# A change to a kernel

A Trainium2 kernel in raw Bass. Each change is traced through the code before it is run; then its result is given, and at the end why.

## The inputs

The reference program's inputs, by name, type and shape:

~~~text
L0_attn_x: float32 [4, 1024, 128]
L0_attn_Wq: float32 [128, 128]
L0_attn_Wk: float32 [128, 128]
L0_attn_Wv: float32 [128, 128]
L0_attn_Wo: float32 [128, 128]
L0_attn_alpha: float32 [1]
L0_ffn_router_w: float32 [64, 128]
L0_ffn_w_gate: float32 [64, 128, 96]
L0_ffn_w_up: float32 [64, 128, 96]
L0_ffn_w_down: float32 [64, 96, 128]
L0_ffn_ws_gate_up: float32 [128, 192]
L0_ffn_ws_down: float32 [96, 128]
~~~

## The kernel

This version passes the check below. Parts that the changes do not touch are left out, as marked.

~~~python
from contextlib import ExitStack
import numpy as np
import concourse.bass as bass
from concourse import mybir
F32 = mybir.dt.float32
BF16 = mybir.dt.bfloat16
I32 = mybir.dt.int32
ALU = mybir.AluOpType
ACT = mybir.ActivationFunctionType
AXX = mybir.AxisListType.X
P = 128
B, S, D = 4, 1024, 128
T = B * S
H, HD = 16, 8
E, TOPK, F = 64, 8, 96
SLOTS = 64
ATT_EPS = 1e-5
LN_EPS = 1e-5
TILES = T // P
CH = 512
NCH = T // CH
NPART = 3
GH = 4
QT = S // P
TRIPS = B * H // (2 * GH)
PROD = NPART * NPART * HD
NORM_K = PROD
NORM_Q = 96
# ... lines 29 to 33 left out
def ge(eng, sem, value):
    if isinstance(value, int) and value <= 0:
        return
    eng.wait_ge(sem, value)
def wait_apart(eng, sem, value, passed):
    ge(eng, sem, value)
    eng.sem_inc(passed, 1)
# ... lines 41 to 48 left out
STEPS = step_list()
NS = len(STEPS)
NT = 2 * NS
ROUTE = 19
# ... lines 53 to 58 left out
            work[n].append((i, (i + 1) * a // len(at), (i + 1) * (a + 1) // len(at)))
    return [sorted(w, reverse=True) for w in work]
VALUES = value_work()
HALF_END = [max(n for n in range(NS) if any(w[0] == i for w in VALUES[n])) for i in (QT // 2, 0)]
def program(nc, x, wq, wqs, wk, wks, wv, wo, alpha, rwt, wgu, wdn, wsgu, wsdn, consts, rope, out):
    with ExitStack() as ctx:
        def sb(name, shape, dt=F32, c=ctx):
            return c.enter_context(nc.sbuf_tensor(name, shape, dt))
        def ps(name, shape, c):
# ... lines 68 to 75 stand in the diff
        att_d = nc.dram_tensor("att_d", [TRIPS, 2, GH * HD, S], F32, kind="Internal").ap()
        ident = sb("ident", [P, P])
        identb = sb("identb", [P, P], BF16)
        mask_d = sb("mask_d", [P, P], BF16)
        mask_t = sb("mask_t", [P, P], BF16)
        cst = sb("cst", [P, consts.shape[1]])
        scale = sb("scale", [P, 1])
        v_all = sb("v_all", [P, TRIPS, QT, 64])
        idx64 = sb("idx64", [SLOTS, E], I32)
        idxp = sb("idxp", [P, E // 2], I32)
        q_d = sb("q_d", [P, 2, GH, S], BF16)
        q_s = sb("q_s", [P, 2, GH, S], BF16)
        k_t = sb("k_t", [P, 2, GH, S], BF16)
        C_MD, C_MT, C_NB, C_TV, C_SI = 128, 256, 384, 416, 448
        with ExitStack() as pc:
            x_all = sb("x_all", [P, TILES, D], F32, pc)
            w_q = sb("w_q", [P, D], F32, pc)
            w_qs = sb("w_qs", [P, D], F32, pc)
            w_k = sb("w_k", [P, D], F32, pc)
            w_ks = sb("w_ks", [P, D], F32, pc)
            w_v = sb("w_v", [P, D], F32, pc)
            w_r = sb("w_r", [P, E], F32, pc)
            tabs = sb("tabs", [P, 2, S], F32, pc)
# ... lines 99 to 102 left out
            al = sb("al", [P, 1], F32, pc)
            xn = sb("xn", [P, 2, 4, D], F32, pc)
            xT = sb("xT", [P, 2, CH], F32, pc)
# ... lines 106 to 109 left out
            sq = sb("sq", [P, 2, CH], F32, pc)
            parts = sb("parts", [P, 2, 2, NPART, CH], BF16, pc)
            nf = sb("nf", [64, CH], F32, pc)
            nres = sb("nres", [64, CH], F32, pc)
            nparts = sb("nparts", [64, 2, NPART, CH], BF16, pc)
            nmax = sb("nmax", [P, 4], F32, pc)
            pe_ = sb("pexp", [P, 4, E], F32, pc)
# ... lines 117 to 122 left out
            selv = sb("selv", [P, 2, 2, E], F32, pc)
            selT = sb("selT", [P, T // 2], F32, pc)
            cand = sb("cand", [P, SLOTS], F32, pc)
            both = sb("both", [E, 2 * SLOTS], F32, pc)
            topv = sb("topv", [E, SLOTS], F32, pc)
            tvc = sb("tvc", [SLOTS, E], F32, pc)
            emp = sb("emp", [SLOTS, E], F32, pc)
            tok = sb("tok", [SLOTS, E], F32, pc)
            with ExitStack() as pp:
                psT = ps("psT", [P, CH], pp)
                psL = ps("psL", [P, CH], pp)
# ... lines 134 to 151 stand in the diff
                    for r in range(0, T + DUMMY, step * P):
                        k = min(step, (T + DUMMY - r) // P)
                        if k:
                            sp.dma_start(routed[r:r + k * P, :].rearrange("(p n) d -> p (n d)", p=P),
                                         zero[:, 0:k * D]).then_inc(s["zero_out"], 16)
# ... lines 157 to 241 stand in the diff
                        for i in range(4):
# ... lines 243 to 329 stand in the diff
                            dve.wait_ge(s["stat"], TILES)
                        nc.vector.bn_aggr(mv[:, n, :], st6[:, n, :]).then_inc(s["stat"], 1)
# ... lines 332 to 372 stand in the diff
                        for i in range(4):
                            mark(nc.vector.match_replace(mr[:, i, :], top8[:, i, :], pe_[:, i, :], -1.0))
                        mark(nc.vector.reduce_sum(wsum[:], top8[:], AXX))
# ... lines 376 to 414 stand in the diff
                        done(nc.vector.match_replace(selT[:], m, selT[:], 0.0))
                    done(nc.vector.tensor_copy(both[:, 0:SLOTS], cand[0:E, :]))
                    done(nc.vector.tensor_copy(both[:, SLOTS:2 * SLOTS], cand[E:P, :]))
                    for r in range(SLOTS // 8):
                        m = topv[:, 8 * r:8 * r + 8]
# ... lines 420 to 437 stand in the diff
                      xT_d=xT_d, att_d=att_d)
        attend(nc, shared, wgu, wdn)
        output(nc, shared, x, wo, wsgu, wsdn, out)
def attend(nc, m, wgu, wdn):
    with ExitStack() as ctx:
        def sb(name, shape, dt=F32):
            return ctx.enter_context(nc.sbuf_tensor(name, shape, dt))
        def ps(name, shape):
            return ctx.enter_context(nc.psum_tensor(name, shape, F32))
        q_d, q_s, k_t = m["q_d"], m["q_s"], m["k_t"]
# ... lines 448 to 463 left out
        gidx = sb("gidx", [P, 2, 1], I32)
        sidx = sb("sidx", [SLOTS, 2, 2], I32)
        ps_d = ps("ps_d", [P, S])
        ps_s = ps("ps_s", [P, S])
        ps_t = ps("ps_t", [P, S])
        ps_o = ps("ps_o", [P, CH])
        ps_m = ps("ps_m", [P, CH])
        names = ("ld0 ld1 d_ready s_ready ln_done r_ready z_done m_done u_ready t_ready p_done pv_done "
                 "o_turned o_step o_out o_stored0 o_stored1 v_loaded v_clear ld_w0 ld_w1 x_idx x_got0 x_got1 xT_ps xT_ok gu_ps "
# ... lines 473 to 479 stand in the diff
            i, heads, pitch = step
            return buf[:, 0:len(heads) * pitch].rearrange("p (c w) -> p c w", c=len(heads))[:, :, 0:P * (i + 1)]
        def unit_of(n):
            return 8 * (n // NS) + (QT - 1 - STEPS[n % NS][0])
        def trips(eng, lead, stages):
            def iteration(t, n, last):
                for ahead, stage in stages:
                    if n + ahead < NT:
                        stage(t, n + ahead)
                    elif not last:
                        stage(t + 1, n + ahead - NT)
            for n in range(-lead, 0):
                for ahead, stage in stages:
                    if n + ahead >= 0:
                        stage(0, n + ahead)
            with eng.Fori(0, TRIPS - 1) as t:
                for n in range(NT):
                    iteration(t, n, False)
            for n in range(NT):
# ... lines 499 to 517 stand in the diff
                ld = s["ld_w%d" % (p % 2)]
                wait_apart(sp, s["y_ps"], YPS0 + t * 4 + p - 1, s["sp_passed"])
# ... lines 520 to 553 stand in the diff
        def _(pool):
            for par in range(2):
                nc.gpsimd.memset(v_aug[:, par], 0.0).then_inc(s["v_clear"], 1)
            pool.wait_ge(s["v_clear"], 2)
            for par in range(2):
                nc.gpsimd.memset(v_aug[:, par, :, :, HD], 1.0).then_inc(s["v_clear"], 1)
            def values(t, par):
                pool.wait_ge(s["pv_done"], PV0 + t * 16 + 8 * par - 8)
                src = m["v_all"][:, bass.ds(t, 1), :, 32 * par:32 * par + 32].rearrange("p o j (c d) -> p (o j) c d", c=GH)
                nc.gpsimd.tensor_copy(v_aug[:, par, :, :, 0:HD], src).then_inc(s["v_loaded"], 1)
            def gather(t, p):
                g = t * 4 + p
                pool.wait_ge(s["y_ok"], YOK0 + 2 * g - 2)
                nc.gpsimd.tensor_copy(gidx[:, p % 2], m["idxp"][:, bass.ds(g, 1)]).then_inc(s["x_idx"], 1)
# ... lines 568 to 572 left out
            def scatter(t, p, e):
                g = t * 4 + p
                if e == 0:
                    nc.gpsimd.tensor_copy(sidx[:, p % 2], m["idx64"][:, bass.ds(2 * g, 2)]).then_inc(s["sc_idx"], 1)
# ... lines 577 to 580 left out
                nc.gpsimd.indirect_dma_start(m["routed"], bass.IndirectOffsetOnAxis(sidx[:, p % 2, e:e + 1], 0),
                                             ys[:, p % 2, e, :], None, compute_op=ALU.add).then_inc(s["scat"], 16)
            def shift(t, n):
# ... lines 584 to 590 left out
                nc.gpsimd.tensor_tensor(z, z, m_buf[:, n % 8, 0:k].unsqueeze(2).to_broadcast([P, k, P * (step[0] + 1)]),
                                        ALU.subtract).then_inc(s["u_ready"], 1)
# ... lines 593 to 603 left out
        def _(act):
            nc.scalar.preload_act_table_set(ACT_SET)
            act.sem_inc(s["p_done"], PD0)
            def log(t, n):
                g = t * NT + n
                step = STEPS[n % NS]
                ge(act, s["z_done"], g - 1)
                act.wait_ge(s["d_ready"], g + 1)
                nc.scalar.activation(seg(r_buf[:, n % 2], step), seg(ps_d, step), ACT.Ln, scale=-2.0).then_inc(s["ln_done"], 1)
            def root(t, n):
# ... lines 614 to 617 left out
                nc.scalar.activation(r, r, ACT.Exp, scale=-0.5).then_inc(s["r_ready"], 1)
            def probs(t, n):
                g = t * NT + n
                step = STEPS[n % NS]
                i, heads, _ = step
# ... lines 623 to 625 left out
                nc.scalar.activation(p_buf[:, u % 2, heads[0]:heads[-1] + 1, 0:P * (i + 1)], seg(ps_t, step),
                                     ACT.Exp).then_inc(s["p_done"], 1)
            def experts(t, n):
                if n % PAIR_AT == 3:
                    g = t * 4 + n // PAIR_AT
                    act.wait_ge(s["gu_ps"], g + 1)
                    nc.scalar.activation(h_a[:], ps_m[:, 128:128 + F], ACT.Exp, scale=-1.0).then_inc(s["gu_exp"], 1)
# ... lines 633 to 735 left out
                    last = nc.vector.tensor_tensor_reduce(out=z[:, a], in0=z[:, a], in1=z[:, a], scale=m["scale"][:], scalar=0.0,
                                                          op0=ALU.mult, op1=ALU.max, accum_out=m_buf[:, n % 8, a:a + 1])
# ... lines 738 to 783 left out
def output(nc, m, x, wo, wsgu, wsdn, out):
    with ExitStack() as ctx:
        def sb(name, shape, dt=F32):
            return ctx.enter_context(nc.sbuf_tensor(name, shape, dt))
        def ps(name, shape):
            return ctx.enter_context(nc.psum_tensor(name, shape, F32))
# ... lines 790 to 806 left out
        block = ctx.enter_context(nc.Block())
        @block.sync
        def _(sp):
            for dst, src in ((w_o, wo), (w_sgu, wsgu), (w_sdn, wsdn)):
                sp.dma_start(dst[:], src).then_inc(s["ld_w"], 16)
            def load(b, hf, first=False):
                g = b * 2 + hf
                ld = s["ld%d" % hf]
                if not first:
                    sp.wait_ge(s["sum"], 2 * g - 2)
                src = m["att_d"][bass.ds(2 * b, 2), :, :, hf * CH:(hf + 1) * CH].rearrange("g p r q -> (g p r) q")
                sp.dma_start(a_t[:, hf], src).then_inc(ld, 16)
                sp.dma_start(x_t[:, hf], m["xT_d"][:, bass.ds(g * CH, CH)]).then_inc(ld, 16)
                for dst, src in ((x_r, x), (r_r, m["routed"])):
                    sp.dma_start(dst[:, hf], src[bass.ds(g * CH, CH), :].rearrange("(n p) d -> p n d", p=P)).then_inc(ld, 16)
            for hf in range(2):
                load(0, hf, True)
            with sp.Fori(1, B) as b:
                for hf in range(2):
                    load(b, hf)
        @block.scalar
        def _(act):
            nc.scalar.preload_act_table_set(ACT_SET)
            with act.Fori(0, B) as b:
                for hf in range(2):
                    g = b * 2 + hf
                    act.wait_ge(s["gu"], g + 1)
                    nc.scalar.activation(sg[:, hf], psg[0:F, hf], ACT.Exp, scale=-1.0).then_inc(s["ex"], 1)
                    act.wait_ge(s["sum"], 2 * g + 2)
                    dst = out[bass.ds(g * CH, CH), :].rearrange("(n p) d -> p n d", p=P)
                    act.dma_start(dst, res[:, hf]).then_inc(s["stored%d" % hf], 16)
            for hf in range(2):
                act.wait_ge(s["stored%d" % hf], 16 * B)
# ... lines 840 to 873 left out
        def _(dve):
            def chunk(b, hf, first):
                g = b * 2 + hf
                dve.wait_ge(s["ex"], g + 1)
                if not first:
                    dve.wait_ge(s["y"], g - 1)
                    dve.wait_ge(s["stored%d" % hf], 16 * b)
                nc.vector.tensor_scalar(sg1[:, hf], sg[:, hf], 1.0, None, ALU.add).then_inc(s["hs"], 1)
                dve.wait_ge(s["hs"], 4 * g + 1)
                nc.vector.reciprocal(sg[:, hf], sg1[:, hf]).then_inc(s["hs"], 1)
                dve.wait_ge(s["hs"], 4 * g + 2)
                nc.vector.tensor_tensor(sg1[:, hf], psg[0:F, hf], sg[:, hf], ALU.mult).then_inc(s["hs"], 1)
                dve.wait_ge(s["hs"], 4 * g + 3)
                nc.vector.tensor_tensor(h_t[:, hf], psu[0:F, hf], sg1[:, hf], ALU.mult).then_inc(s["hs"], 1)
                dve.wait_ge(s["ld%d" % hf], 64 * (b + 1))
                nc.vector.tensor_tensor(acc[:, hf], x_r[:, hf], r_r[:, hf], ALU.add).then_inc(s["sum"], 1)
                dve.wait_ge(s["sum"], 2 * g + 1)
                dve.wait_ge(s["y"], g + 1)
                nc.vector.tensor_tensor(res[:, hf], psy[:, hf].rearrange("p (n d) -> p n d", n=4), acc[:, hf],
                                        ALU.add).then_inc(s["sum"], 1)
            for hf in range(2):
                chunk(0, hf, True)
            with dve.Fori(1, B) as b:
                for hf in range(2):
                    chunk(b, hf, False)
# ... lines 899 to 905 left out
    consts = np.zeros((P, 449), np.float32)
# ... lines 907 to 916 left out
    rope = np.stack([np.cos(freq)[pair], sign * np.sin(freq)[pair]], 1).astype(np.float32)
    x = a(L0_attn_x).reshape(T, D)
    wq, wk = a(L0_attn_Wq), a(L0_attn_Wk)
# ... lines 920 to 932 left out
~~~

## The check

Each version is built for the chip and then run in the instruction-level simulator with its race detector on. The run must end, and the outputs must be finite and agree with the reference within bounds. A version can fail by a data race, a semaphore race, a deadlock, NaN or inf, wrong values, a read of memory that it has not written, or a refusal by the build. The simulator fills memory that was never written with NaN and refuses most reads of bytes that still belong to an earlier tile. The race detector takes semaphore waits and drains, with what follows from them, as order. Queue order serves between TensorE's matmuls and transposes, except in the row-tile case below; on another engine it does not order a compute instruction's write after an earlier compute instruction's read, whatever the distance. It also counts as data races, when nothing orders them, two engines on one PSUM bank and 32-partition quadrant, reads included; two matmuls from different row tiles of one tiling mode into one bank and quadrant; and two Pool instructions in which different Q7 cores both read or both write the same 16 partitions, the cores being counted from each operand's start partition. A wait on an engine's compute instruction covers its earlier compute instructions. Most reads of SBUF or PSUM bytes last written under another tensor's name are refused, padding included.

## Change 1, to the kernel above

~~~diff
--- before.py
+++ after.py
@@ -68,8 +68,8 @@
             return c.enter_context(nc.psum_tensor(name, shape, F32))
         def sem(name, c=ctx):
             return c.enter_context(nc.semaphore(name))
-        qk_parts = nc.dram_tensor("qk_parts", [TRIPS, 2, 8, NPART * HD, S], BF16, kind="Internal").ap()
-        nrm_parts = nc.dram_tensor("nrm_parts", [TRIPS, 2, 8, NPART, S], BF16, kind="Internal").ap()
+        qk_parts = nc.dram_tensor("qk_parts", [B, 2, NPART, D, S], BF16, kind="Internal").ap()
+        nrm_parts = nc.dram_tensor("nrm_parts", [B, 2, NPART, H, S], BF16, kind="Internal").ap()
         rows = nc.dram_tensor("rows", [T + DUMMY, ROW], F32, kind="Internal").ap()
         routed = nc.dram_tensor("routed", [T + DUMMY, D], F32, kind="Internal").ap()
         xT_d = nc.dram_tensor("xT_d", [P, T], F32, kind="Internal").ap()
@@ -134,18 +134,33 @@
                 psV = ps("psV", [P, CH], pp)
                 psQ = ps("psQ", [P, 4, CH], pp)
                 psN = ps("psN", [P, CH], pp)
-                names = ("ld_x ld_w ld_c consts_cast stat seps lnv rstd_ready zeroed zero_out scl xn_ready "
-                         "xT_ps xT_ready lg_ps q_ps k_ps v_ps v_out turned cast resid n_ps n_ready "
-                         "nmax_ready pexp routing selT_ps selT_ready st_xn0 st_xn1 st_xT0 st_xT1 st_parts0 st_parts1 st_nrm0 st_nrm1 st_w0 st_w1 dve_passed sp_passed").split()
+                names = ("ld_w ld_c ld_rope consts_cast stat seps lnv rstd_ready zeroed zero_out scl xn_ready "
+                         "xT_ps xT_ready lg_ps q_ps k_ps v_ps v_out turned cast resid n_ps n_ready n_cast n_resid "
+                         "nmax_ready pexp routing selT_ps selT_ready st_xn0 st_xn1 st_xT0 st_xT1 st_parts0 st_parts1 "
+                         "st_nrm0 st_nrm1 st_w0 st_w1 dve_passed sp_passed found tv_ps").split()
                 s = {n: sem(n, pp) for n in names}
+                XG = 4
+                ld_x = [sem("ld_x%d" % i, pp) for i in range(XG)]
                 block = pp.enter_context(nc.Block())
-                XG = 4
                 xv = x.rearrange("(n p) d -> p n d", p=P)
+                STORES = (("xn", 1), ("xT", 1), ("parts", 1), ("w", 1), ("nrm", 2))
+                def chunks(eng, stage, after):
+                    stage(0, 0)
+                    with eng.Fori(0, B - 1) as b:
+                        stage(b, 1)
+                        after(b, 0)
+                        stage(b + 1, 0)
+                        after(b, 1)
+                    stage(B - 1, 1)
+                    after(B - 1, 0)
+                    after(B - 1, 1)
                 @block.sync
                 def _(sp):
-                    for g in range(XG):
-                        n = TILES // XG
-                        sp.dma_start(x_all[:, g * n:(g + 1) * n, :], xv[:, g * n:(g + 1) * n, :]).then_inc(s["ld_x"], 16)
+                    n = TILES // XG
+                    sp.dma_start(x_all[:, 0:n, :], xv[:, 0:n, :]).then_inc(ld_x[0], 16)
+                    sp.dma_start(cst[:], consts).then_inc(s["ld_c"], 16)
+                    for g in range(1, XG):
+                        sp.dma_start(x_all[:, g * n:(g + 1) * n, :], xv[:, g * n:(g + 1) * n, :]).then_inc(ld_x[g], 16)
                     sp.wait_ge(s["zeroed"], 1)
                     sp.dma_start(rows[T:T + DUMMY, :], zero[0:DUMMY, 0:ROW]).then_inc(s["zero_out"], 16)
                     step = 13
@@ -157,85 +172,84 @@
                     done = (T + DUMMY) // P * P
                     sp.dma_start(routed[done:T + DUMMY, :], zero[0:T + DUMMY - done, 0:D]).then_inc(s["zero_out"], 16)
                     nz = 2 + -(-(done // P) // step)
-                    def chunk(b, hf):
+                    def stage(b, hf):
                         g = b * 2 + hf
                         sp.wait_ge(s["xn_ready"], g * 4 + 4)
                         sp.dma_start(rows[bass.ds(g * CH, CH), 0:D].rearrange("(n p) d -> p n d", p=P),
                                      xn[:, hf]).then_inc(s["st_xn%d" % hf], 16)
-                        wait_apart(sp, s["xT_ready"], g + 1, s["sp_passed"])
+                        wait_apart(sp, s["xT_ready"], g + 2, s["sp_passed"])
                         sp.dma_start(xT_d[:, bass.ds(g * CH, CH)], xT[:, hf]).then_inc(s["st_xT%d" % hf], 16)
-                        sp.wait_ge(s["resid"], g * 6 + 4)
-                        for w in range(2):
-                            for gp in range(2):
-                                for part in range(NPART):
-                                    dst = qk_parts[bass.ds(b * 2 + gp, 1), w, :, part * HD:(part + 1) * HD,
-                                                   hf * CH:(hf + 1) * CH]
-                                    sp.dma_start(dst.rearrange("o h d s -> (o h) d s"),
-                                                 parts[64 * gp:64 * gp + 64, hf, w, part, :]).then_inc(s["st_parts%d" % hf], 16)
-                        sp.wait_ge(s["routing"], g * ROUTE + ROUTE)
+                        wait_apart(sp, s["resid"], 4 + g * 4 + 4, s["sp_passed"])
+                        dst = qk_parts[bass.ds(b, 1), :, :, :, hf * CH:(hf + 1) * CH]
+                        sp.dma_start(dst.rearrange("o w a p s -> p (o w a) s"),
+                                     parts[:, hf].rearrange("p w a s -> p (w a) s")).then_inc(s["st_parts%d" % hf], 16)
+                    def after(b, hf):
+                        g = b * 2 + hf
+                        wait_apart(sp, s["routing"], g * ROUTE + ROUTE, s["sp_passed"])
                         sp.dma_start(rows[bass.ds(g * CH, CH), D:ROW].rearrange("(n p) d -> p n d", p=P),
                                      wts[:, hf]).then_inc(s["st_w%d" % hf], 16)
-                        sp.wait_ge(s["resid"], g * 6 + 6)
+                        wait_apart(sp, s["n_resid"], 2 + g * 2 + 2, s["sp_passed"])
                         for w in range(2):
-                            for gp in range(2):
-                                dst = nrm_parts[bass.ds(b * 2 + gp, 1), w, :, :, hf * CH:(hf + 1) * CH]
-                                sp.dma_start(dst.rearrange("o h a s -> (o h) a s"),
-                                             nparts[32 * w + 8 * gp:32 * w + 8 * gp + 8, hf]).then_inc(s["st_nrm%d" % hf], 16)
-                    with sp.Fori(0, B) as b:
-                        for hf in range(2):
-                            chunk(b, hf)
+                            dst = nrm_parts[bass.ds(b, 1), w, :, :, hf * CH:(hf + 1) * CH]
+                            sp.dma_start(dst.rearrange("o a h s -> h (o a) s"),
+                                         nparts[32 * w:32 * w + H, hf]).then_inc(s["st_nrm%d" % hf], 16)
+                    chunks(sp, stage, after)
                     sp.wait_ge(s["zero_out"], 16 * nz)
                     for hf in range(2):
-                        for name, dmas in (("xn", 1), ("xT", 1), ("parts", 12), ("w", 1), ("nrm", 4)):
-                            sp.wait_ge(s["st_%s%d" % (name, hf)], 16 * B * dmas)
+                        for name, dmas in STORES:
+                            sp.wait_ge(s["st_%s%d" % (name, hf)], 16 * dmas * (B + 1))
                 @block.gpsimd
                 def _(pool):
                     nc.gpsimd.memset(zero[:], 0.0).then_inc(s["zeroed"], 1)
-                    pool.wait_ge(s["zeroed"], 1)
-                    nc.gpsimd.memset(q_d[64:P], 1.0).then_inc(s["zeroed"], 1)
-                    pool.wait_ge(s["zeroed"], 2)
-                    nc.gpsimd.memset(q_s[64:P], 0.0).then_inc(s["zeroed"], 1)
-                    pool.wait_ge(s["zeroed"], 3)
-                    nc.gpsimd.memset(k_t[64:P], 0.0).then_inc(s["zeroed"], 1)
-                    pool.wait_ge(s["zeroed"], 4)
-                    nc.gpsimd.memset(k_t[NORM_Q:NORM_Q + NPART], 1.0).then_inc(s["zeroed"], 1)
-                    pool.wait_ge(s["zeroed"], 5)
-                    def chunk(b, hf):
-                        g = b * 2 + hf
+                    def stage(b, hf):
+                        g = b * 2 + hf
+                        ge(pool, s["n_resid"], 2 * g)
                         for w in range(2):
-                            pool.wait_ge(s["cast"], g * 8 + 3 * w + 1)
+                            pool.wait_ge(s["cast"], 6 + g * 6 + 3 * w + 1)
                             nc.gpsimd.tensor_tensor(res[:, w], qf[:, w], parts[:, hf, w, 0, :],
                                                     ALU.subtract).then_inc(s["resid"], 1)
-                            pool.wait_ge(s["cast"], g * 8 + 3 * w + 3)
+                            pool.wait_ge(s["cast"], 6 + g * 6 + 3 * w + 3)
                             nc.gpsimd.tensor_tensor(parts[:, hf, w, 2, :], res[:, w], parts[:, hf, w, 1, :],
                                                     ALU.subtract).then_inc(s["resid"], 1)
-                        pool.wait_ge(s["cast"], g * 8 + 7)
-                        nc.gpsimd.tensor_tensor(nres[:], nf[:], nparts[:, hf, 0, :], ALU.subtract).then_inc(s["resid"], 1)
-                        pool.wait_ge(s["cast"], g * 8 + 8)
+                    def after(b, hf, ahead=1):
+                        g = b * 2 + hf
+                        pool.wait_ge(s["resid"], 4 + g * 4 + 4 + 4 * ahead)
+                        pool.wait_ge(s["n_resid"], g * 2 + 2)
+                        pool.wait_ge(s["n_cast"], g * 2 + 1)
+                        nc.gpsimd.tensor_tensor(nres[:], nf[:], nparts[:, hf, 0, :], ALU.subtract).then_inc(s["n_resid"], 1)
+                        pool.wait_ge(s["n_cast"], g * 2 + 2)
                         nc.gpsimd.tensor_tensor(nparts[:, hf, 2, :], nres[:], nparts[:, hf, 1, :],
-                                                ALU.subtract).then_inc(s["resid"], 1)
-                    with pool.Fori(0, B) as b:
-                        for hf in range(2):
-                            chunk(b, hf)
+                                                ALU.subtract).then_inc(s["n_resid"], 1)
+                    stage(0, 0)
+                    with pool.Fori(0, B - 1) as b:
+                        stage(b, 1)
+                        after(b, 0)
+                        stage(b + 1, 0)
+                        after(b, 1)
+                    stage(B - 1, 1)
+                    after(B - 1, 0)
+                    after(B - 1, 1, 0)
                 @block.scalar
                 def _(act):
-                    for dst, src in ((w_q, wq), (w_qs, wqs), (w_k, wk), (w_ks, wks), (w_v, wv), (w_r, rwt), (al, alpha)):
+                    for dst, src in ((w_r, rwt), (w_q, wq), (w_qs, wqs), (w_k, wk), (w_ks, wks), (w_v, wv), (al, alpha)):
                         act.dma_start(dst[:], src).then_inc(s["ld_w"], 16)
-                    act.dma_start(cst[:], consts).then_inc(s["ld_c"], 16)
-                    act.dma_start(tabs[:], rope).then_inc(s["ld_c"], 16)
+                    act.dma_start(tabs[:], rope).then_inc(s["ld_rope"], 16)
+                    act.sem_inc(s["xT_ready"], 1)
+                    act.sem_inc(s["pexp"], 4)
+                    act.sem_inc(s["v_out"], 1)
+                    act.sem_inc(s["cast"], 6)
+                    act.sem_inc(s["selT_ready"], 2)
+                    for hf in range(2):
+                        for name, dmas in STORES:
+                            act.sem_inc(s["st_%s%d" % (name, hf)], 16 * dmas)
                     nc.scalar.preload_act_table_set(ACT_SET)
-                    act.wait_ge(s["ld_w"], 16 * 7)
-                    nc.scalar.activation(scale[:], al[:], ACT.Exp,
-                                         scale=float(np.log(np.sqrt(np.float32(HD)) / np.log(np.float32(1 + HD))))
-                                         ).then_inc(s["scl"], 1)
                     act.wait_ge(s["seps"], 1)
                     nc.scalar.activation(rstd[:], rstd[:], ACT.Ln).then_inc(s["lnv"], 1)
                     act.wait_ge(s["lnv"], 1)
                     nc.scalar.activation(rstd[:], rstd[:], ACT.Exp, scale=-0.5).then_inc(s["rstd_ready"], 1)
-                    def chunk(b, hf, first):
-                        g = b * 2 + hf
-                        if not first:
-                            act.wait_ge(s["st_xT%d" % hf], 16 * b)
+                    def stage(b, hf):
+                        g = b * 2 + hf
+                        act.wait_ge(s["st_xT%d" % hf], 16 * (b + 1))
                         act.wait_ge(s["xT_ps"], g + 1)
                         nc.scalar.activation(xT[:, hf], psT[:], ACT.Copy).then_inc(s["xT_ready"], 1)
                         act.wait_ge(s["nmax_ready"], g + 1)
@@ -243,87 +257,103 @@
                             nc.scalar.activation(pe_[:, i, :], psL[:, i * E:(i + 1) * E], ACT.Exp,
                                                  bias=nmax[:, i:i + 1]).then_inc(s["pexp"], 1)
                         for w in range(2):
-                            if not first:
-                                act.wait_ge(s["st_parts%d" % hf], 16 * 12 * b)
-                            act.wait_ge(s["turned"], g * 6 + 3 * w + 3)
+                            act.wait_ge(s["st_parts%d" % hf], 16 * (b + 1))
+                            act.wait_ge(s["turned"], 6 + g * 6 + 3 * w + 3)
                             nc.scalar.activation(parts[:, hf, w, 0, :], qf[:, w], ACT.Copy).then_inc(s["cast"], 1)
                             nc.scalar.activation(sq[:, w], qf[:, w], ACT.Square).then_inc(s["cast"], 1)
-                            act.wait_ge(s["resid"], g * 6 + 2 * w + 1)
+                            act.wait_ge(s["resid"], 4 + g * 4 + 2 * w + 1)
                             nc.scalar.activation(parts[:, hf, w, 1, :], res[:, w], ACT.Copy).then_inc(s["cast"], 1)
-                            if w == 0:
-                                act.wait_ge(s["v_ps"], g + 1)
-                                dst = v_all[:, bass.ds(b * 2, 2), 4 * hf:4 * hf + 4, :]
-                                nc.scalar.activation(dst, psV[:].rearrange("p (i g c) -> p g i c", i=4, g=2),
-                                                     ACT.Copy).then_inc(s["v_out"], 1)
-                        if not first:
-                            act.wait_ge(s["st_nrm%d" % hf], 16 * 4 * b)
-                        act.wait_ge(s["n_ready"], g + 1)
-                        nc.scalar.activation(nparts[:, hf, 0, :], nf[:], ACT.Copy).then_inc(s["cast"], 1)
-                        act.wait_ge(s["resid"], g * 6 + 5)
-                        nc.scalar.activation(nparts[:, hf, 1, :], nres[:], ACT.Copy).then_inc(s["cast"], 1)
+                        act.wait_ge(s["v_ps"], g + 1)
+                        dst = v_all[:, bass.ds(b * 2, 2), 4 * hf:4 * hf + 4, :]
+                        nc.scalar.activation(dst, psV[:].rearrange("p (i g c) -> p g i c", i=4, g=2),
+                                             ACT.Copy).then_inc(s["v_out"], 1)
+                    def after(b, hf):
+                        g = b * 2 + hf
                         act.wait_ge(s["selT_ps"], g + 1)
-                        nc.scalar.activation(selT[:, bass.ds(g * 256, 256)], psL[:, 256:512], ACT.Copy).then_inc(s["selT_ready"], 1)
-                    for hf in range(2):
-                        chunk(0, hf, True)
-                    with act.Fori(1, B) as b:
-                        for hf in range(2):
-                            chunk(b, hf, False)
+                        nc.scalar.activation(selT[:, bass.ds(g * 256, 256)], psT[:, 0:256], ACT.Copy).then_inc(s["selT_ready"], 1)
+                        act.wait_ge(s["st_nrm%d" % hf], 32 * (b + 1))
+                        act.wait_ge(s["n_ready"], g + 2)
+                        nc.scalar.activation(nparts[:, hf, 0, :], nf[:], ACT.Copy).then_inc(s["n_cast"], 1)
+                        act.wait_ge(s["n_resid"], 2 + g * 2 + 1)
+                        nc.scalar.activation(nparts[:, hf, 1, :], nres[:], ACT.Copy).then_inc(s["n_cast"], 1)
+                    chunks(act, stage, after)
+                    act.wait_ge(s["ld_w"], 16 * 7)
+                    nc.scalar.activation(scale[:], al[:], ACT.Exp,
+                                         scale=float(np.log(np.sqrt(np.float32(HD)) / np.log(np.float32(1 + HD))))
+                                         ).then_inc(s["scl"], 1)
                 @block.tensor
                 def _(pe):
+                    pe.wait_ge(s["ld_c"], 16)
                     pe.wait_ge(s["ld_w"], 16 * 7)
-                    pe.wait_ge(s["ld_c"], 32)
-                    def chunk(b, hf, first):
+                    def norms(b, hf):
+                        g = b * 2 + hf
+                        pe.wait_ge(s["cast"], 6 + g * 6 + 5)
+                        pe.wait_ge(s["n_ready"], g + 1)
+                        for w in range(2):
+                            last = nc.tensor.matmul(psN[32 * w:32 * w + 32, :], cst[:, C_NB:C_NB + 32], sq[:, w],
+                                                    start=True, stop=True)
+                        last.then_inc(s["n_ps"], 1)
+                    def turn_selected(b, hf):
+                        g = b * 2 + hf
+                        pe.wait_ge(s["routing"], g * ROUTE + ROUTE)
+                        for j in range(2):
+                            last = nc.tensor.transpose(psT[:, j * P:(j + 1) * P],
+                                                       selv[:, j].rearrange("p a e -> p (a e)"), cst[:, 0:P])
+                        last.then_inc(s["selT_ps"], 1)
+                    def stage(b, hf, between=None):
                         g = b * 2 + hf
                         pe.wait_ge(s["xn_ready"], g * 4 + 4)
-                        if not first:
-                            pe.wait_ge(s["xT_ready"], g)
+                        pe.wait_ge(s["xT_ready"], g + 1)
+                        pe.wait_ge(s["selT_ready"], g + 1)
                         for i in range(4):
                             last = nc.tensor.transpose(psT[:, i * P:(i + 1) * P], xn[:, hf, i, :], cst[:, 0:P])
                         last.then_inc(s["xT_ps"], 1)
-                        pe.wait_ge(s["xT_ready"], g + 1)
-                        if not first:
-                            pe.wait_ge(s["selT_ready"], g)
+                        if between:
+                            norms(*between)
+                        pe.wait_ge(s["xT_ready"], g + 2)
+                        pe.wait_ge(s["pexp"], g * 4 + 4)
                         for i in range(4):
                             last = nc.tensor.matmul(psL[:, i * E:(i + 1) * E], xT[:, hf, i * P:(i + 1) * P], w_r[:],
                                                     start=True, stop=True)
                         last.then_inc(s["lg_ps"], 1)
                         for w, (wa, wb) in enumerate(((w_q, w_qs), (w_k, w_ks))):
-                            if not first:
-                                pe.wait_ge(s["turned"], (g - 1) * 6 + 3 * w + 2)
+                            pe.wait_ge(s["turned"], g * 6 + 3 * w + 2)
                             nc.tensor.matmul(psQ[:, 2 * w, :], wa[:], xT[:, hf], start=True, stop=True)
                             nc.tensor.matmul(psQ[:, 2 * w + 1, :], wb[:], xT[:, hf], start=True, stop=True)\
                                 .then_inc(s["k_ps" if w else "q_ps"], 1)
-                        if not first:
-                            pe.wait_ge(s["v_out"], g)
+                        pe.wait_ge(s["v_out"], g + 1)
                         for i in range(4):
                             last = nc.tensor.matmul(psV[:, i * P:(i + 1) * P], xT[:, hf, i * P:(i + 1) * P], w_v[:],
                                                     start=True, stop=True)
                         last.then_inc(s["v_ps"], 1)
-                        pe.wait_ge(s["cast"], g * 8 + 5)
-                        if not first:
-                            pe.wait_ge(s["n_ready"], g)
-                        for w in range(2):
-                            last = nc.tensor.matmul(psN[32 * w:32 * w + 32, :], cst[:, C_NB:C_NB + 32], sq[:, w],
-                                                    start=True, stop=True)
-                        last.then_inc(s["n_ps"], 1)
-                        pe.wait_ge(s["routing"], g * ROUTE + ROUTE)
-                        for j in range(2):
-                            last = nc.tensor.transpose(psL[:, 256 + j * P:256 + (j + 1) * P],
-                                                       selv[:, j].rearrange("p a e -> p (a e)"), cst[:, 0:P])
-                        last.then_inc(s["selT_ps"], 1)
-                    chunk(0, 0, True)
-                    chunk(0, 1, False)
-                    with pe.Fori(1, B) as b:
-                        for hf in range(2):
-                            chunk(b, hf, False)
+                    stage(0, 0)
+                    with pe.Fori(0, B - 1) as b:
+                        stage(b, 1, (b, 0))
+                        turn_selected(b, 0)
+                        stage(b + 1, 0, (b, 1))
+                        turn_selected(b, 1)
+                    stage(B - 1, 1, (B - 1, 0))
+                    turn_selected(B - 1, 0)
+                    norms(B - 1, 1)
+                    turn_selected(B - 1, 1)
+                    pe.wait_ge(s["found"], 2 * (SLOTS // 8) * 2 + 2)
+                    nc.tensor.transpose(psT[0:SLOTS, 0:E], topv[:], cst[0:E, 0:E]).then_inc(s["tv_ps"], 1)
                 @block.vector
                 def _(dve):
-                    dve.wait_ge(s["ld_c"], 32)
+                    dve.sem_inc(s["turned"], 6)
+                    dve.sem_inc(s["resid"], 4)
+                    dve.sem_inc(s["n_ready"], 1)
+                    dve.sem_inc(s["n_resid"], 2)
+                    for buf, value in ((q_d, 1.0), (q_s, 0.0), (k_t, 0.0)):
+                        nc.vector.memset(buf[64:P], value).then_inc(s["consts_cast"], 1)
+                    dve.wait_ge(s["consts_cast"], 3)
+                    nc.vector.memset(k_t[NORM_Q:NORM_Q + NPART], 1.0).then_inc(s["consts_cast"], 1)
+                    dve.wait_ge(s["ld_c"], 16)
                     for dst, c0 in ((identb, 0), (mask_d, C_MD), (mask_t, C_MT), (ident, 0)):
                         nc.vector.tensor_copy(dst[:], cst[:, c0:c0 + P]).then_inc(s["consts_cast"], 1)
                     for n in range(TILES):
                         if n % (TILES // XG) == 0:
-                            dve.wait_ge(s["ld_x"], 16 * XG)
+                            dve.wait_ge(ld_x[n // (TILES // XG)], 16)
                         nc.vector.bn_stats(st6[:, n, :], x_all[:, n, :]).then_inc(s["stat"], 1)
                     for n in range(TILES):
                         if n == 0:
@@ -332,41 +362,45 @@
                     dve.wait_ge(s["stat"], 2 * TILES)
                     nc.vector.tensor_scalar(rstd[:], mv[:, :, 1], LN_EPS, None, ALU.add).then_inc(s["seps"], 1)
                     dve.wait_ge(s["rstd_ready"], 1)
-                    def chunk(b, hf, first, second):
-                        g = b * 2 + hf
-                        if not first:
-                            dve.wait_ge(s["st_xn%d" % hf], 16 * b)
+                    def normalise(b, hf):
+                        g = b * 2 + hf
+                        dve.wait_ge(s["st_xn%d" % hf], 16 * (b + 1))
+                        if not isinstance(g, int):
+                            dve.wait_ge(s["xT_ps"], g - 1)
+                        elif g >= 2:
                             dve.wait_ge(s["xT_ps"], g - 1)
                         for i in range(4):
                             n = g * 4 + i
                             nc.vector.tensor_scalar(xn[:, hf, i, :], x_all[:, bass.ds(n, 1), :].rearrange("p o d -> p (o d)"),
                                                     mv[:, bass.ds(n, 1), 0], rstd[:, bass.ds(n, 1)],
                                                     ALU.subtract, ALU.mult).then_inc(s["xn_ready"], 1)
+                    def stage(b, hf, following):
+                        g = b * 2 + hf
                         dve.wait_ge(s["lg_ps"], g + 1)
-                        if not (first and not second):
-                            dve.wait_ge(s["pexp"], g * 4)
+                        dve.wait_ge(s["pexp"], g * 4 + 4)
                         nc.vector.tensor_reduce(nmax[:], psL[:, 0:256].rearrange("p (i e) -> p i e", i=4), AXX, ALU.max,
                                                 negate=True).then_inc(s["nmax_ready"], 1)
-                        n_turn = 0
+                        if following:
+                            normalise(*following)
                         for w in range(2):
                             dve.wait_ge(s["k_ps" if w else "q_ps"], g + 1)
                             nc.vector.tensor_tensor(ra[:, w], psQ[:, 2 * w, :], tabs[:, 0, hf * CH:(hf + 1) * CH],
                                                     ALU.mult).then_inc(s["turned"], 1)
                             nc.vector.tensor_tensor(rb[:, w], psQ[:, 2 * w + 1, :], tabs[:, 1, hf * CH:(hf + 1) * CH],
                                                     ALU.mult).then_inc(s["turned"], 1)
-                            n_turn += 2
-                            dve.wait_ge(s["turned"], g * 6 + 3 * w + 2)
-                            if not (first and not second):
-                                dve.wait_ge(s["cast"], (g - 1) * 8 + 3 * w + 2)
-                                dve.wait_ge(s["resid"], (g - 1) * 6 + 2 * w + 1)
+                            dve.wait_ge(s["turned"], 6 + g * 6 + 3 * w + 2)
+                            dve.wait_ge(s["cast"], g * 6 + 3 * w + 2)
+                            dve.wait_ge(s["resid"], g * 4 + 2 * w + 1)
                             nc.vector.tensor_tensor(qf[:, w], ra[:, w], rb[:, w], ALU.add).then_inc(s["turned"], 1)
+                    def after(b, hf):
+                        g = b * 2 + hf
                         count = [0]
                         def mark(ins):
                             ins.then_inc(s["routing"], 1)
                             count[0] += 1
                         def settled():
                             wait_apart(dve, s["routing"], g * ROUTE + count[0], s["dve_passed"])
-                        wait_apart(dve, s["pexp"], g * 4 + 4, s["dve_passed"])
+                        wait_apart(dve, s["pexp"], g * 4 + 8, s["dve_passed"])
                         for i in range(4):
                             mark(nc.vector.max(top8[:, i, :], pe_[:, i, :]))
                         settled()
@@ -376,39 +410,43 @@
                         settled()
                         mark(nc.vector.tensor_scalar(sel[:], mr[:], 0.0, None, ALU.is_lt))
                         mark(nc.vector.reciprocal(rws[:], wsum[:]))
+                        dve.wait_ge(s["selT_ready"], g + 2)
                         settled()
-                        if not (first and not second):
-                            dve.wait_ge(s["selT_ps"], g)
                         for i in range(4):
                             mark(nc.vector.tensor_scalar(selv[:, i % 2, i // 2, :], sel[:, i, :],
                                                          cst[:, bass.ds(C_TV + g * 4 + i, 1)], None, ALU.mult))
-                        if not first:
-                            dve.wait_ge(s["st_w%d" % hf], 16 * b)
+                        dve.wait_ge(s["st_w%d" % hf], 16 * (b + 1))
                         for i in range(4):
                             mark(nc.vector.scalar_tensor_tensor(wts[:, hf, i, :], pe_[:, i, :], rws[:, i:i + 1], sel[:, i, :],
                                                                 ALU.mult, ALU.mult))
                         assert count[0] == ROUTE
+                    def norm(b, hf):
+                        g = b * 2 + hf
                         dve.wait_ge(s["n_ps"], g + 1)
-                        if not (first and not second):
-                            dve.wait_ge(s["resid"], (g - 1) * 6 + 6)
+                        dve.wait_ge(s["n_resid"], g * 2 + 1)
                         nc.vector.tensor_scalar(nf[:], psN[0:64, :], -0.25 * ATT_EPS, None, ALU.add).then_inc(s["n_ready"], 1)
-                    chunk(0, 0, True, False)
-                    chunk(0, 1, True, True)
-                    with dve.Fori(1, B) as b:
-                        for hf in range(2):
-                            chunk(b, hf, False, False)
-            with ExitStack() as pp:
-                psX = ps("psX", [P, CH], pp)
-                s = {n: sem(n, pp) for n in "found tv_ps idx_ready idx_cast".split()}
-                block = pp.enter_context(nc.Block())
-                @block.vector
-                def _(dve):
+                    normalise(0, 0)
+                    dve.wait_ge(s["ld_rope"], 16)
+                    stage(0, 0, (0, 1))
+                    after(0, 0)
+                    with dve.Fori(0, B - 1) as b:
+                        stage(b, 1, (b + 1, 0))
+                        norm(b, 0)
+                        after(b, 1)
+                        stage(b + 1, 0, (b + 1, 1))
+                        norm(b, 1)
+                        after(b + 1, 0)
+                    stage(B - 1, 1, None)
+                    norm(B - 1, 0)
+                    after(B - 1, 1)
+                    norm(B - 1, 1)
                     n = 0
                     def done(ins):
                         nonlocal n
                         n += 1
                         ins.then_inc(s["found"], 1)
                         dve.wait_ge(s["found"], n)
+                    dve.wait_ge(s["selT_ready"], NCH + 2)
                     for r in range(SLOTS // 8):
                         m = cand[:, 8 * r:8 * r + 8]
                         done(nc.vector.max(m, selT[:]))
@@ -420,18 +458,14 @@
                         done(nc.vector.max(m, both[:]))
                         done(nc.vector.match_replace(both[:], m, both[:], 0.0))
                     dve.wait_ge(s["tv_ps"], 1)
-                    done(nc.vector.tensor_scalar(emp[:], psX[0:SLOTS, 0:E], 0.0, cst[0:SLOTS, C_SI:C_SI + 1],
+                    done(nc.vector.tensor_scalar(emp[:], psT[0:SLOTS, 0:E], 0.0, cst[0:SLOTS, C_SI:C_SI + 1],
                                                  ALU.is_equal, ALU.mult))
-                    done(nc.vector.tensor_scalar(tok[:], psX[0:SLOTS, 0:E], -1.0, float(T), ALU.mult, ALU.add))
+                    done(nc.vector.tensor_scalar(tok[:], psT[0:SLOTS, 0:E], -1.0, float(T), ALU.mult, ALU.add))
                     done(nc.vector.tensor_tensor(tok[:], tok[:], emp[:], ALU.add))
                     done(nc.vector.tensor_copy(idx64[:], tok[:]))
                     pairs = tok[:].rearrange("c (r o) -> c o r", o=2)
                     done(nc.vector.tensor_copy(idxp[0:SLOTS, :], pairs[:, 0, :]))
                     done(nc.vector.tensor_copy(idxp[SLOTS:P, :], pairs[:, 1, :]))
-                @block.tensor
-                def _(pe):
-                    pe.wait_ge(s["found"], 2 * (SLOTS // 8) * 2 + 2)
-                    nc.tensor.transpose(psX[0:SLOTS, 0:E], topv[:], cst[0:E, 0:E]).then_inc(s["tv_ps"], 1)
         shared = dict(ident=ident, identb=identb, q_d=q_d, q_s=q_s, k_t=k_t,
                       mask_d=mask_d, mask_t=mask_t, scale=scale, v_all=v_all, idx64=idx64,
                       idxp=idxp, qk_parts=qk_parts, nrm_parts=nrm_parts, rows=rows, routed=routed,
@@ -473,7 +507,7 @@
                  "gu_exp h_step hT_ps hT_ok y_ps y_ok sc_idx scat dve_passed sp_passed pool_passed").split()
         s = {n: ctx.enter_context(nc.semaphore("b_" + n)) for n in names}
         block = ctx.enter_context(nc.Block())
-        LOADS = 9 + 9 + 3 + 2
+        LOADS = 3 * NPART * NPART + 2
         PAIR_AT = NT // 4
         PV0, YPS0, YOK0, PD0 = 9, 2, 4, 1
         def seg(buf, step):
@@ -499,19 +533,19 @@
                 iteration(TRIPS - 1, n, True)
         @block.sync
         def _(sp):
-            def load(t, par):
+            def load(b, gp, par):
                 ld = s["ld%d" % par]
-                h0 = 4 * par
-                src = m["qk_parts"][bass.ds(t, 1)].rearrange("o w h r s -> (o w) r h s")
-                nrm = m["nrm_parts"][bass.ds(t, 1)].rearrange("o w h a s -> (o w) a h s")
+                h0 = 8 * gp + GH * par
+                src = m["qk_parts"][bass.ds(b, 1)].rearrange("o w a (h d) s -> (o w) a d h s", d=HD)
+                nrm = m["nrm_parts"][bass.ds(b, 1)].rearrange("o w a h s -> (o w) a h s")
                 for a in range(NPART):
-                    for b in range(NPART):
-                        r = (a * NPART + b) * HD
-                        qa = src[0, a * HD:(a + 1) * HD, h0:h0 + GH, :]
+                    k0 = a * NPART * HD
+                    for c in range(NPART):
+                        r = k0 + c * HD
+                        qa = src[0, a, :, h0:h0 + GH, :]
                         sp.dma_start(q_d[r:r + HD, par], qa).then_inc(ld, 16)
                         sp.dma_start(q_s[r:r + HD, par], qa).then_inc(ld, 16)
-                    r = a * NPART * HD
-                    sp.dma_start(k_t[r:r + NPART * HD, par], src[1, :, h0:h0 + GH, :]).then_inc(ld, 16)
+                        sp.dma_start(k_t[r:r + HD, par], src[1, c, :, h0:h0 + GH, :]).then_inc(ld, 16)
                 sp.dma_start(q_d[NORM_Q:NORM_Q + NPART, par], nrm[0, :, h0:h0 + GH, :]).then_inc(ld, 16)
                 sp.dma_start(k_t[NORM_K:NORM_K + NPART, par], nrm[1, :, h0:h0 + GH, :]).then_inc(ld, 16)
             def weights(t, p):
@@ -520,34 +554,39 @@
                 e0 = t * 8 + 2 * p
                 sp.dma_start(w_gu[:, p % 2], wgu[bass.ds(e0, 2)].rearrange("e d f -> d e f")).then_inc(ld, 16)
                 sp.dma_start(w_dn[:, p % 2], wdn[bass.ds(e0, 2)].rearrange("e f d -> f e d")).then_inc(ld, 16)
-            load(0, 0)
-            load(0, 1)
-            weights(0, 0)
-            weights(0, 1)
             def store(t, k):
                 par, hh = k // 2, k % 2
                 wait_apart(sp, s["o_out"], t * 4 + k + 2, s["sp_passed"])
                 for c in range(GH):
                     sp.dma_start(m["att_d"][bass.ds(t, 1), par, c * HD:(c + 1) * HD, CH * (1 - hh):CH * (2 - hh)]
                                  .rearrange("o r q -> (o r) q"), o_n[32 * c:32 * c + HD, hh, :]).then_inc(s["o_stored%d" % hh], 16)
-            with sp.Fori(0, TRIPS - 1) as t:
+            def trip(b, gp, last):
+                t = b * 2 + gp
+                after = (b, 1) if gp == 0 else (b + 1, 0)
                 weights(t, 2)
                 store(t, 0)
-                sp.wait_ge(s["s_ready"], t * NT + NS)
-                load(t + 1, 0)
+                if not last:
+                    wait_apart(sp, s["s_ready"], t * NT + NS, s["sp_passed"])
+                    load(*after, 0)
                 weights(t, 3)
                 store(t, 1)
-                weights(t + 1, 0)
+                if not last:
+                    weights(t + 1, 0)
                 store(t, 2)
-                sp.wait_ge(s["s_ready"], t * NT + NT)
-                load(t + 1, 1)
-                weights(t + 1, 1)
+                if not last:
+                    wait_apart(sp, s["s_ready"], t * NT + NT, s["sp_passed"])
+                    load(*after, 1)
+                    weights(t + 1, 1)
                 store(t, 3)
-            weights(TRIPS - 1, 2)
-            store(TRIPS - 1, 0)
-            weights(TRIPS - 1, 3)
-            for k in range(1, 4):
-                store(TRIPS - 1, k)
+            load(0, 0, 0)
+            load(0, 0, 1)
+            weights(0, 0)
+            weights(0, 1)
+            with sp.Fori(0, B - 1) as b:
+                trip(b, 0, False)
+                trip(b, 1, False)
+            trip(B - 1, 0, False)
+            trip(B - 1, 1, True)
             for hh in range(2):
                 sp.wait_ge(s["o_stored%d" % hh], 16 * 4 * (1 + 2 * TRIPS))
         @block.gpsimd
~~~

### Trace

1. Hunks in order.
- DRAM: `qk_parts` becomes [B,2,NPART,D,S] and `nrm_parts` [B,2,NPART,H,S].
- Semaphores: adds `ld_rope`, `n_cast`, `n_resid`, `found`, `tv_ps` and four `ld_x`, 49 in the phase. `chunks` gives a skewed order.
- SP: `stage`/`after` stores, one parts DMA and two nrm DMAs per chunk.
- Pool: loses the q/k memsets; its chunk is split.
- ACT: pre-increments semaphores; selT is read from psT; `scale` comes last.
- PE: `norms` and `turn_selected` move after the next chunk's start; the last transpose goes to psT.
- DVE: memsets, `normalise` one chunk ahead, `norm` separate, final search in the same block; psX goes.
- attend: `LOADS`, new load indices, `trip`.

2. Do both engines' seeds on one semaphore make a race? `dve.sem_inc(s["resid"], 4)` meets Pool's increments. Pool's first follows `cast` >= 7, which ACT reaches after `turned` >= 9, behind DVE's seed. ACT's wait at 5 therefore needs 4 + 1. `n_resid`: Pool's first `after` waits for 2, the DVE seed, before adding. Ordered.

3. ACT seeds the store semaphores with 16, or 32 for nrm, and SP's DMAs add later. The first xn DMA needs `xn_ready` 4, behind DVE's `st_xn0` >= 16. The w DMA follows DVE's `st_w` wait. xT, parts and nrm follow ACT work after the seeds. Can a later DMA help meet an earlier wait? At b=1 `st_xn0` >= 32 is 16 + 16, and the next xn0 DMA needs the data written after that wait. nrm: 32(b+1), both DMAs counted. End: 16*dmas*(B+1) = 80 or 160, exact. The DMA page of the Trainium skill asks for a semaphore that is 0 at first DMA use; here arithmetic stays exact because each seed precedes the first DMA, and attend's final count 16*4*(1+2*TRIPS) holds one surplus group too.

4. psT has three uses. PE `stage(g)` waits `xT_ready` >= g+1 (seed 1, so chunk g-1 copied) and `selT_ready` >= g+1 (seed 2, so selection g-2 copied). `turn_selected(g)` follows stage(g+1), which waited `xT_ready` >= g+3, so the xT copy is over. At the tail, turn(6), norms(7), turn(7) run with no stage between: may turn(7) overwrite selection 6 unread? turn(7) waits routing 152, and DVE's after(7) passed `selT_ready` >= 9 = 2+7 before selv. That also frees selv. Final transpose: `found` >= 16+2+16 = 34, begun only after `selT_ready` >= NCH+2 = 10. Closed by that line.

5. psL: the matmul for g waits `pexp` >= 4g+4, meaning four exps of g-1 with seed 4; those followed DVE's reduce through `nmax_ready`. DVE and ACT do not meet in the bank. psQ: `turned` >= 6g+3w+2 is chunk g-1's two products. psV: `v_out` >= g+1. psN: `n_ready` >= g+1 is norm(g-1). Banks: 1+1+1+4+1 = 8.

6. `pe_` is single: may ACT's exp of g+1 overwrite it while after(g) reads? DVE order is stage(0), after(0), stage(1), norm(0), after(1), stage(2). The reduce of g+1 stands behind after(g), and its `nmax_ready` covers earlier DVE work.

7. Same-engine write after read. `ra`: the add of g-1 must finish. DVE waits `q_ps` >= g+1; PE ran norms(g-1) before it, at `cast` >= 6+6(g-1)+5, which ACT reached after `turned` of both adds. Ordered. `res` on Pool, w=1: the read at resid 4g+4 precedes the next write, which waits `cast` 6g+10, behind ACT's wait for resid 4g+5. w=0: ACT had waited 4g+3 in g-1, past the read at 4g+2. `nres`: `n_resid` >= 2g+2 covers the previous read. qf: cast 6g+3w+2 and resid 4g+2w+1 are precisely chunk g-1's readers. `sq`: ACT's square g needs `turned` from adds behind `q_ps`, behind norms(g-1). nf: norm(g) waits `n_resid` >= 2g+1, Pool's first subtraction of g-1, which waited ACT's `n_cast`. top8, mr, sel, rws are covered by `settled` waits; 4+4+1+2+4+4 = 19.

8. Deadlock in first trips. PE stage(1) needs xn_ready 8, written by normalise(0,1) inside DVE stage(0). norms(0): cast 11, n_ready 1 seed. DVE norm(0) follows n_ps 1. PE turn(0) has routing 19 from after(0), itself needing selT_ready 2 and st_w0 16. ACT after(0): n_ready 2, then n_resid 3 from Pool after(0), which needs resid 12 (stage(1) done) and n_cast 1. DVE after(1): selT_ready 3, available. PE stage(2): norms(1) needs cast 17 and n_ready 2, available. Middle, g=4: normalise(4) needs st_xn0 48, stored in SP stage(2), after SP after(0), needing n_resid 4 and routing 19; no backward edge.

9. Tail: DVE stage(7), norm(6), after(7), norm(7). norms(7) needs n_ready 8 = 1+7. Pool after(6) resid 36 = 4+32; after(7,ahead 0) 36. ACT after(6) st_nrm0 128 = 32+96, after(7) n_ready 9. All met.

10. Loads and buffers. Each bn_stats group waits for its own `ld_x`; `tabs` has `ld_rope`; xn reuse waits `st_xn` and `xT_ps` >= g-1. xT, parts, nparts and wts wait for their stores at b+1. DVE writes the q/k pads, and `consts_cast` >= 3 orders k_t[96:99] after k_t[64:P]. Memset on DVE into SBUF is legal. `al` and `scale` wait ld_w 112.

11. Layout. The parts store matches [128,6,512] on both sides: w stride 3DS is three times a's DS. Partition 64gp+8h+d is (8gp+h)*8+d. nrm: 16 partitions by 3 by 512; o has size 1. Load: `(h d)` with h0 = 8gp+4par gives [8,4,S]; k rows k0+8c take part c, the old part*HD+d. LOADS = 27+2 = 29, and the code issues 9*3+2. Consumer waits on `ld` are left out, though LOADS is the shared name.

12. `trip`: t = 2b+gp; after gp=1 it loads (b+1,0); trip(3,0) loads (3,1); trip(3,1) loads nothing and stores k=0..3. The order of weights, stores and waits equals the old one.

13. Weighing: no fault is found. The riskiest new access is turn_selected(7) into psT over selection 6, closed by `dve.wait_ge(s["selT_ready"], g + 2)` ahead of routing. Remaining doubt lies in the seeded DMA semaphores and the left-out lines. The forecast is a pass.

Verdict before the run: it passes the check (chance of passing: 85 in 100).

### Result

The version passed the check.

## Why change 1 passed

A near version failed with a data race:

~~~text
PsumBankConflict: PSUM bank conflict (core 0): DVE READ(psL) and the earlier PE WRITE(psL) both use PSUM bank 1, partitions 0-31, and nothing orders them: the earlier instruction is PE instruction #36 and engine DVE is only synchronized with PE instructions through #26.
Prior Instruction I-676 :  PE Matmult out=[dt.float32@psL_set+384:[[512, 128], [1, 128]]] in=[dt.float32@cst_set:[[449, 128], [1, 128]], dt.float32@selv_set+128:[[256, 128], [1, 128]]] start_tensor_calc=True stop_tensor_calc=True is_transpose=True tile_size=(128, 128) tile_position=(0, 0)  update:S[selT_ps]++1
[cut]
~~~

From that version to this one (the hunks that bear on the fault; 5 others are left out):

~~~diff
--- before.py
+++ after.py
@@ -238,5 +239,5 @@
                     act.sem_inc(s["v_out"], 1)
                     act.sem_inc(s["cast"], 6)
-                    act.sem_inc(s["selT_ready"], 1)
+                    act.sem_inc(s["selT_ready"], 2)
                     for hf in range(2):
                         for name, dmas in STORES:
@@ -269,4 +270,6 @@
                     def after(b, hf):
                         g = b * 2 + hf
+                        act.wait_ge(s["selT_ps"], g + 1)
+                        nc.scalar.activation(selT[:, bass.ds(g * 256, 256)], psT[:, 0:256], ACT.Copy).then_inc(s["selT_ready"], 1)
                         act.wait_ge(s["st_nrm%d" % hf], 32 * (b + 1))
                         act.wait_ge(s["n_ready"], g + 2)
@@ -274,6 +277,4 @@
                         act.wait_ge(s["n_resid"], 2 + g * 2 + 1)
                         nc.scalar.activation(nparts[:, hf, 1, :], nres[:], ACT.Copy).then_inc(s["n_cast"], 1)
-                        act.wait_ge(s["selT_ps"], g + 1)
-                        nc.scalar.activation(selT[:, bass.ds(g * 256, 256)], psL[:, 256:512], ACT.Copy).then_inc(s["selT_ready"], 1)
                     chunks(act, stage, after)
                     act.wait_ge(s["ld_w"], 16 * 7)
@@ -296,7 +297,6 @@
                         g = b * 2 + hf
                         pe.wait_ge(s["routing"], g * ROUTE + ROUTE)
-                        pe.wait_ge(s["selT_ready"], g + 1)
                         for j in range(2):
-                            last = nc.tensor.transpose(psL[:, 256 + j * P:256 + (j + 1) * P],
+                            last = nc.tensor.transpose(psT[:, j * P:(j + 1) * P],
                                                        selv[:, j].rearrange("p a e -> p (a e)"), cst[:, 0:P])
                         last.then_inc(s["selT_ps"], 1)
~~~

The delicate place is where the selection transposes land. PE runs `turn_selected(b, 0)` after starting the next chunk, and the transposes wait only for `routing`. DVE finishes `after(0)`, then does the next chunk's reduce of `psL[:, 0:256]`, and nothing makes PE wait for that reduce.

The near version wrote `psL[:, 256 + j * P:...]`, and its run failed there. Counting PE instructions from the code, #26 is the last logits matmul of stage 1 (what `lg_ps` covers) and #36 is the second transpose of chunk 0. So the DVE read is likely stage 1's reduce. The columns differ, but the bank is the same. The rule, from the message and the PSUM page, is that two engines on one bank and quadrant need an order.

Here the target is `psT[:, j * P:(j + 1) * P]`, which DVE reads only at the end, after `tv_ps`. ACT's xT copy of the following chunk is already behind PE's `pe.wait_ge(s["xT_ready"], g + 2)`. `pe.wait_ge(s["selT_ready"], g + 1)`, with seed 2, keeps the next xT transposes off an uncopied selection. In the tail no stage stands between the last two turns, and `dve.wait_ge(s["selT_ready"], g + 2)` ahead of `routing` does it.

On a chip. No chip run of this version is shown, and a pass in the simulator leaves that open.

The trace in hindsight. The forecast was right. Step 4 decided it: it traces the three uses of psT, including the tail, and its counts hold (seed 2, 9 = 2+7, `found` 34, 10 = NCH+2). Step 5 closes psL for logits, exps and reduce, but does not say why the transposes had to leave that bank; the near run supplies that. The result settles, for the checker, the doubt about seeded DMA semaphores in steps 3 and 13. Step 11 rested on left-out consumer waits for the `ld` count of 29; the pass bears it out.

To carry over. When a pipeline skew moves a PE write past the start of the next chunk, list every engine that may still touch that PSUM bank in the new order, whichever columns it uses, and find the wait that orders each, also in the tail where the loop's waits are missing.
